# A change to a kernel

A Trainium2 kernel in raw Bass. Each change is traced through the code before it is run; then its result is given, and at the end why.

## The inputs

From the reference program:

~~~python
kernel_name = 'mk_macaron_d1_jaxref_r8_5dbe2b'
~~~

The reference program's inputs, by name, type and shape:

~~~text
L0_attn_hidden_tokens: float32 [8, 512, 128]
L0_attn_W_in: float32 [128, 644]
L0_attn_conv_w: float32 [384, 4]
L0_attn_conv_b: float32 [384]
L0_attn_dt_bias: float32 [4]
L0_attn_A_log: float32 [4]
L0_attn_D_param: float32 [4]
L0_attn_norm_w: float32 [256]
L0_attn_W_out: float32 [256, 128]
L0_attn_rms_w: float32 [128]
L0_attn_mlp_w1: float32 [128, 512]
L0_attn_mlp_b1: float32 [512]
L0_attn_mlp_w2: float32 [512, 128]
L0_attn_mlp_b2: float32 [128]
L0_ffn_ln1_w: float32 [128]
L0_ffn_ln1_b: float32 [128]
L0_ffn_ln2_w: float32 [128]
L0_ffn_ln2_b: float32 [128]
L0_ffn_conv_w: float32 [128, 1, 3]
L0_ffn_attn_w: float32 [128, 384]
L0_ffn_proj_w: float32 [128, 128]
L0_ffn_router_w: float32 [128, 4]
L0_ffn_expert_wv: float32 [4, 128, 1024]
L0_ffn_expert_proj: float32 [4, 512, 128]
~~~

## The kernel

This version passes the check below. Parts that the changes do not touch are left out, as marked.

~~~python
import concourse.bass as bass
from concourse import mybir
from contextlib import ExitStack
F32 = mybir.dt.float32
BF16 = mybir.dt.bfloat16
I32 = mybir.dt.int32
ALU = mybir.AluOpType
ACT = mybir.ActivationFunctionType
AX_X = mybir.AxisListType.X
P = 128
EPS = 1e-5
HEADS, HD = 16, 8
GROUP = 4
GROUPS = HEADS // GROUP
HALF = 64
# ... lines 16 to 18 left out
K_ROWS = ((2, 3, 4), (1, 5), (0,))
MROW = 6 * HD
SHIFTS = 2
KROW = MROW + SHIFTS
STACK_DMAS = 24
# ... lines 24 to 29 stand in the diff
MLP = 512
ATANH_TERMS = 8
PACK = {}
# ... lines 33 to 39 stand in the diff
NO_FILL = ("stats", "norm", "high", "mid", "low", "pv_last", "e_stats", "e_norm", "store", "gather", "combine", "load",
           "conv", "step_size", "BC", "xs", "mh_var", "mh_norm")
FRONT = [("stats",), ("norm",), ("hT",), ("qk", 0), ("qk", 1), ("v",), ("high",), ("mid",), ("low",)]
# ... lines 43 to 53 left out
def expert_steps():
    steps = [("hb", 0)]
    for u in range(UNITS):
        steps += [("gate", u), ("value", u)]
        if u == 0:
# ... lines 59 to 67 stand in the diff
             ("z", 1), ("conv", 1), ("step_size",), ("BC",), ("sums",), ("xs", 0), ("xs", 1), ("xsT", 0), ("xsT", 1), ("BT",), ("G",)]
            + [("decay", j) for j in range(4)] + [("state", j) for j in range(3)] + [("head_decay", j) for j in range(1, 4)]
            + [("Y0",), ("Y1",)]
            + [("sumsq",), ("out",), ("mh_var",), ("mh_norm",), ("hT",)] + [("up", c) for c in range(4)]
            + [("mlp",), ("back",)])
# ... lines 73 to 79 stand in the diff
    if half == 0:
        return row if row < LAG else 2 * row - LAG
    return 2 * row + LAG + 1 if row < rows - LAG else rows + row
def turn(i, rows):
    def steps(stage, row, half=0, first=0, last=None):
        at = ffn(half, row, rows) if stage != "M" else row
        here = 0 <= row < rows
        return [(stage, at, row, half, step) if here else None for step in STEPS[stage][first:last]]
    return [steps("F", i - LAG, 1) + steps("F", i + 1),
            steps("C", i) + steps("C", i - LAG, 1),
            steps("B", i - LAG - 1, 1) + steps("B", i),
            steps("M", i - 1, first=M_CUT) + steps("M", i, last=M_CUT),
            steps("E", i - LAG - 1, 1) + steps("E", i),
# ... lines 93 to 108 stand in the diff
def fills(order):
    pieces, whole, count = {}, {}, [0, 0]
    for _, stage, at, _, _, step in order:
        mine = whole.setdefault((stage, at), {}) if stage in "EM" else pieces.setdefault(at, {})
        if step[0] not in NO_FILL:
# ... lines 114 to 118 left out
    for lane, stage, at, row, half, _ in order:
# ... lines 120 to 122 left out
    assert all(next(stage, None) is None for stage in running.values())
XROWS = 5
def build_program(nc, A):
    NB, T, C = A["x"].shape
    NT = T // P
# ... lines 128 to 133 stand in the diff
        def sb(name, shape, dt=F32):
            return ctx.enter_context(nc.sbuf_tensor(name, shape, dt))
# ... lines 136 to 140 left out
        ident = sb("ident", [P, P])
        identb = sb("identb", [P, P], BF16)
        upto = sb("upto", [P, P])
        after = sb("after", [P, P])
        ones = sb("ones", [P, P])
        spots = sb("spots", [P, 4, P], BF16)
        ramps = sb("ramps", [P, 2, HALF], BF16)
        cosT = sb("cosT", [P, 512])
        sinT = sb("sinT", [P, 512])
# ... lines 150 to 156 stand in the diff
        w1 = sb("w1", [P, MLP])
        w2 = sb("w2", [P, 4, P])
        negA = sb("negA", [P, MH])
        tie = sb("tie", [P, EXPERTS])
# ... lines 161 to 163 left out
        before = sb("before", [P, EXPERTS, EXPERTS, 4])
# ... lines 165 to 167 left out
        def v(name, k=0, n=1):
            a = PACK[name][0] + k
            return vec[:, a:a + n]
        X = [sb(f"x{k}", [P, 4, P]) for k in range(XROWS)]
# ... lines 172 to 184 left out
        high = [sb(f"high{k}", [P, T], BF16) for k in range(2)]
        midl = [sb(f"mid{k}", [P, T], BF16) for k in range(2)]
        low = [sb(f"low{k}", [P, T], BF16) for k in range(2)]
        stk = [[sb(f"stq{k}", [P, 8, T], BF16), sb(f"stk{k}", [P, 8, T], BF16)] for k in range(2)]
# ... lines 189 to 195 left out
        yT = sb("yT", [P, T])
        u1 = [sb(f"u1_{k}", [P, 4, P]) for k in range(2)]
# ... lines 198 to 201 left out
        e_hn = u
# ... lines 203 to 207 left out
        tiles_before = sb("tiles_before", [P, EXPERTS, EXPERTS, 4])
        base = sb("base", [P, EXPERTS])
        place = sb("place", [P, 4, EXPERTS])
        passed = sb("passed", [P, UNITS, EXPERTS - 1])
# ... lines 212 to 222 stand in the diff
        m_pw = sb("m_pw", [P, 4])
        m_r = sb("m_r", [P, 4])
        mu = sb("mu", [P, 4, P])
        uT = sb("uT", [P, T])
# ... lines 227 to 232 left out
        BT = sb("BT", [NS, T])
# ... lines 234 to 254 left out
        ga = [scratch[:, T * k:T * (k + 1)] for k in range(4)]
        gb, gt = ([conv[:, q + k] for k in range(2)] for q in (0, 2))
# ... lines 257 to 266 stand in the diff
            m_gtanh m_ga m_tmp m_x
        """.split()
        s = {n: ctx.enter_context(nc.semaphore(n)) for n in names}
        a_freed = [s[f"a_freed{k}"] for k in range(PAIRS)]
        w_freed = [s[f"w_freed{k}"] for k in range(SINGLES)]
        order = plan(NB)
        a_fill, w_fill = fills(order)
        block = ctx.enter_context(nc.Block())
        def used(eng, freed, steps, fill):
            for slot in range(len(freed)):
                counts = [t // len(freed) + 2 for t in steps if t % len(freed) == slot]
# ... lines 278 to 283 left out
        def w_used(eng, *steps, fill=None):
            used(eng, w_freed, steps, fill)
# ... lines 286 to 292 left out
        def row_ready(eng, row, half):
            if half:
                eng.wait_ge(s["m_x"], row + 1)
            else:
                eng.wait_ge(s["x_loaded"], 16 * (row + 1))
# ... lines 298 to 307 left out
                return [(k - 2, 1, 0, 384), (k - 2, 3, 384, 128)]
            return [(q, 2, 256 * q, 256) for q in range(2)]
# ... lines 310 to 323 stand in the diff
                def stack(side, piece, product):
                    for a in range(2):
                        first = HALF * a + HD * product
                        sp.dma_start(stk[n % 2][side][first:first + HD, :, :],
                                     piece[side][HALF * a:HALF * a + HALF, :]).then_inc(s["a_stacked"], 16)
                for task in FRONT:
                    kind = task[0]
                    if kind == "high" and n >= 2:
                        sp.wait_ge(s["a_filled"], a_fill[n - 2]["exp", GROUPS - 1, TILES - 1] + 1)
# ... lines 333 to 342 stand in the diff
                    if task[0] == "shift":
                        g = task[1]
                        sp.wait_ge(s["a_shiftT"], n * GROUPS + g + 1)
                        for piece in range(SHIFTS):
                            sp.dma_start(stk[n % 2][0][MROW + piece:P:HALF, 2 * g:2 * g + 2, :],
                                         shiftT[GROUP * piece:GROUP * (piece + 1), :]).then_inc(s["a_shifted"], 16)
# ... lines 349 to 355 left out
            def loads_of(n, row, half):
                sp.wait_ge(s["e_scattered"], 64 * (n + 1))
                if n > 0:
                    sp.wait_ge(s["w_filled"], w_fill["E", n - 1]["value", UNITS - 1] + 1)
                sp.dma_start(hb[:], hd[n % 2].rearrange("(u p) c -> p u c", p=P)).then_inc(s["e_loaded"], 16)
                yield
            def gather(n, row, half):
                tiles = od[n % 2].rearrange("(u p) c -> p u c", p=P)
                if n >= 2:
                    sp.wait_ge(s["e_gathered"], 64 * (n - 1))
                for k, (first, last) in enumerate(((0, PART), (PART, UNITS))):
                    w_used(sp, w_fill["E", n]["down", last - 1])
                    sp.dma_start(tiles[:, first:last], ob[:, first:last]).then_inc(s["e_stored"], 16)
                    yield
                yield
                if half:
                    sp.wait_ge(s["e_x"], n + 1)
                    sp.dma_start(out_v[row:row + 1].rearrange("b p j c -> p (b j) c"),
                                 X[row % XROWS][:]).then_inc(s["out_stored"], 16)
                    if row + XROWS < NB:
                        sp.wait_ge(s["out_stored"], 16 * (row + 1))
                        sp.wait_ge(s["x_loaded"], 16 * (row + XROWS))
                        load(row + XROWS)
                yield
            def mamba(i, row, half):
# ... lines 381 to 386 stand in the diff
                sp.dma_start(dst[:], src).then_inc(s["weights_loaded"], 16)
# ... lines 388 to 396 stand in the diff
        def _(pe):
            def transpose4(dst, src, ind):
                for j in range(4):
                    last = pe.transpose(dst(j), src(j), ind)
                return last
            def front(n, row, half):
                for task in FRONT:
# ... lines 404 to 408 left out
                    if kind == "qk":
                        ring, _, _ = p_slot(t)
                        p_used(pe, fill=t)
                    else:
                        flat, _, _ = w_slot(t)
# ... lines 414 to 417 left out
                    elif kind == "qk":
                        side = task[1]
# ... lines 420 to 431 left out
            def core(n, row, half):
# ... lines 433 to 444 left out
                def masked(ring, by_key, blocks, diagonal):
                    at = [2 * diagonal(c, w) // P for _, _, c, w in blocks]
                    for part in range(2):
                        for a in range(2):
                            rows = slice(HALF * a, HALF * a + HALF)
                            bank = ring[:, a, :].rearrange("p (b w) -> p b w", w=HALF)
                            dst = (bank[:, at[0] + part, :] if len(at) == 1 else
# ... lines 452 to 456 left out
                for task in CORE:
# ... lines 458 to 463 left out
                    if paired(task):
                        ring, _, _ = p_slot(t)
                        p_used(pe, fill=t)
                    else:
                        flat, _, _ = w_slot(t)
                        w_used(pe, fill=t)
                    if kind == "max":
                        _, g, k = task
# ... lines 472 to 474 left out
                        for q, j, c, w in max_blocks(k):
                            for a in range(2):
                                rows = slice(HALF * a, HALF * a + MROW)
                                last = pe.matmul(ring[:, a, c:c + w], stq[rows, 2 * g + q, j * P:(j + 1) * P],
                                                 stk_[rows, 2 * g + q, 0:w], start=False, stop=True, skip_group_check=True)
                    elif kind == "shift":
                        g = task[1]
                        pe.wait_ge(s["a_shift"], n * GROUPS + g + 1)
                        dst = flat[0:GROUP * SHIFTS, 0:T // 2].bitcast(BF16)
                        last = transpose4(lambda j: dst[:, j * P:(j + 1) * P], lambda j: shift[:, j, :], identb[:])
                    elif kind == "exp":
                        _, g, k = task
# ... lines 487 to 489 left out
                        for q, kb, c, w in exp_blocks(k):
                            for a in range(2):
                                rows = slice(HALF * a, HALF * a + KROW)
# ... lines 493 to 504 left out
            def back(n, row, half):
                for task in BACK:
# ... lines 507 to 511 left out
                    flat, _, _ = w_slot(t)
                    reads = {("yT",): [("back", GROUPS - 1)], ("proj",): [("yT",)], ("logits",): [("e_hT",)]}.get(task, [])
# ... lines 514 to 540 left out
                    last.then_inc(s["w_filled"], 1)
# ... lines 542 to 547 left out
            def experts(n, row, half):
# ... lines 549 to 551 left out
                expert = []
                for task in EXPERT:
                    t = step.get(task)
                    kind, u = task
                    ring, _, _ = w_slot(t)
# ... lines 557 to 566 stand in the diff
                            pe.wait_ge(s["e_tile"], n + 1)
                            pe.reg_load(numbers, tile_e[n % 2][0:1, :])
                            expert = [pe.snap(number, min_val=0, max_val=EXPERTS - 1) for number in numbers]
                            pe.wait_ge(s["e_loaded"], 16 * (n + 1))
                        for k, tile in enumerate(range(PART * u, min(PART * (u + 1), UNITS))):
# ... lines 572 to 583 stand in the diff
            def mamba(i, row, half):
                step = w_fill["M", i]
                def chunk(ring, w, src, n0, m=P):
                    return pe.matmul(ring, w[:, n0:n0 + m], src[:], start=True, stop=True)
# ... lines 588 to 597 left out
                for task in MAMBA:
# ... lines 599 to 603 left out
                    ring, _, _ = w_slot(t)
                    reads = {"xbc": [step["uT",]], "up": [step["hT",]]}.get(kind, [])
                    if task == ("state", 0):
                        reads = [step["BT",]]
                    elif kind == "Y0":
                        reads = [step["xsT", 0], step["xsT", 1]] + [step["state", j] for j in range(3)]
                    elif kind == "back":
                        reads = [step["mlp",]]
# ... lines 612 to 684 left out
                    last.then_inc(s["w_filled"], 1)
                    yield
            numbers = [pe.alloc_register(f"expert{u}") for u in range(UNITS)]
            pe.wait_ge(s["const_loaded"], 16 * len(loads))
            pe.wait_ge(s["setup_dve2"], 1)
            schedule(order, {"F": front, "C": core, "B": back, "E": experts, "M": mamba, "G": gather, "L": loads_of})
        @block.scalar
# ... lines 692 to 697 stand in the diff
                    if kind == "hT":
                        t = a_fill[n][task]
                        flat, freed, filled = w_slot(t)
                        act.wait_ge(s["w_filled"], filled)
                        act.activation(hT[:, 2:], flat[:], ACT.Identity, scale=v("ln1_w"), bias=v("ln1_b")).then_inc(freed, 1)
                    elif kind == "high":
                        if n > 0:
                            act.wait_ge(s["a_stacked"], n * STACK_DMAS * 16)
# ... lines 706 to 715 stand in the diff
                    act.wait_ge(s["a_pv"], (n * GROUPS + g + 1) * len(PRODUCTS))
                    if g > 0:
# ... lines 718 to 720 left out
                    copy(osb[:], obank[:]).then_inc(s["a_osb"], 1)
                for task in CORE:
                    kind = task[0]
                    if kind in ("shift", "exp"):
                        ring, freed, filled = (p_slot if kind == "exp" else w_slot)(a_fill[n][task])
                        act.wait_ge(s["a_filled" if kind == "exp" else "w_filled"], filled)
                    if kind == "shift":
                        copy(shiftT[:], ring[0:GROUP * SHIFTS, 0:T // 2].bitcast(BF16)).then_inc(s["a_shiftT"], 1)
                        act.wait_ge(s["a_shiftT"], n * GROUPS + task[1] + 1)
                        act.sem_inc(freed, 1)
                    elif kind == "exp":
                        _, g, k = task
# ... lines 733 to 741 left out
            def back(n, row, half):
                for task in BACK:
# ... lines 744 to 749 left out
                    elif kind == "e_hT":
                        act.activation(e_hT[:], flat[:], ACT.Identity, scale=v("ln2_w"), bias=v("ln2_b")).then_inc(freed, 1)
# ... lines 752 to 757 left out
            def experts(n, row, half):
                step = w_fill["E", n]
                for task in EXPERT:
                    t = step.get(task)
                    kind, u = task
                    if t is not None and kind != "value":
                        ring, freed, filled = w_slot(t)
                        act.wait_ge(s["w_filled"], filled)
                    if kind == "hb":
                        first, last = PART * u, min(PART * (u + 1), UNITS)
# ... lines 768 to 778 stand in the diff
                        copy(ob[:, u, :], ring[:, 0:P]).then_inc(freed, 1)
                    yield
            def mamba(i, row, half):
                step = w_fill["M", i]
                for task in MAMBA:
# ... lines 784 to 787 left out
                    if kind in ("uT", "xbc", "z", "sums", "BT", "decay", "head_decay", "hT", "up", "mlp"):
                        act.wait_ge(s["w_filled"], filled)
                    if kind == "uT":
                        copy(uT[:], ring[:]).then_inc(freed, 1)
# ... lines 792 to 847 left out
        def _(pool):
# ... lines 849 to 857 left out
            def core(n, row, half):
                src, mv, rstd = X[row % XROWS], a_mv[n % 2], a_r[n % 2]
# ... lines 860 to 871 left out
            def back(n, row, half):
                for task in BACK:
                    if task[0] == "e_stats":
                        rsqrt(e_r, e_pw, s["e_var"], n + 1, s["e_rstd"])
                    elif task[0] == "rank":
                        pool.wait_ge(s["e_slot"], n + 1)
                        if n >= 2:
                            pool.wait_ge(s["e_loaded"], 16 * (n - 1))
                        else:
                            pool.wait_ge(s["e_zeroed"], 32)
                        for j in range(4):
                            pool.indirect_dma_start(hd[n % 2], bass.IndirectOffsetOnAxis(slot[n % 2][:, j:j + 1], 0),
                                                    e_hn[:, j, :], None).then_inc(s["e_scattered"], 16)
                    yield
            def gather(n, row, half):
                for task in GATHER:
                    if task[0] == "gather":
                        pool.wait_ge(s["e_stored"], 32 * (n + 1))
                        if n > 0:
                            pool.wait_ge(s["e_x"], n)
                        for j in range(4):
                            pool.indirect_dma_start(got[:, j, :], None, od[n % 2],
                                                    bass.IndirectOffsetOnAxis(slot[n % 2][:, j:j + 1], 0)).then_inc(s["e_gathered"], 16)
                    yield
# ... lines 896 to 902 stand in the diff
                for task in MAMBA:
                    t = step.get(task)
# ... lines 905 to 932 left out
                    elif kind == "mh_var":
                        rsqrt(m_r, m_pw, s["m_var3"], i + 1, s["m_rstd3"])
                        pool.tensor_tensor(tmp[:], mh[:], x1[:], ALU.add).then_inc(s["m_tmp"], 1)
# ... lines 936 to 938 left out
            for e in range(EXPERTS):
                pool.memset(tie[:, e:e + 1], float(EXPERTS - e)).then_inc(s["setup_pool"], 1)
# ... lines 941 to 943 left out
            pool.memset(vx[0][:, :, :, HD:HD + 1], 1.0).then_inc(s["setup_pool"], 1)
            pool.memset(vx[1][:, :, :, HD:HD + 1], 1.0).then_inc(s["setup_pool"], 1)
            pool.memset(hb[:].rearrange("p u c -> p (u c)"), 0.0).then_inc(s["setup_pool"], 1)
            pool.memset(before[:].rearrange("p e f k -> p (e f k)"), 0.0).then_inc(s["setup_pool"], 1)
            pool.wait_ge(s["setup_pool"], 14)
            for e in range(1, EXPERTS):
# ... lines 950 to 955 stand in the diff
            def linker(sem, per, n):
                count = [0]
                def link(ins):
                    count[0] += 1
                    ins.then_inc(sem, 1)
                    dve.wait_ge(sem, n * per + count[0])
# ... lines 962 to 970 left out
            def front(n, row, half):
                link, count = linker(s["a_link"], F_LINKS, n)
                src, mv, rstd = X[row % XROWS], a_mv[n % 2], a_r[n % 2]
# ... lines 974 to 989 left out
                for task in FRONT[2:]:
# ... lines 991 to 1005 left out
                    elif kind == "qk":
                        side = task[1]
# ... lines 1008 to 1027 left out
                            dve.tensor_tensor(low[side][:], rqk[side], midl[side][:], ALU.subtract).then_inc(s["a_low"], 1)
# ... lines 1029 to 1037 left out
            def core(n, row, half):
                link, count = linker(s["c_link"], C_LINKS, n)
                for task in CORE:
# ... lines 1041 to 1048 left out
                    if kind == "max":
                        _, g, k = task
# ... lines 1051 to 1075 left out
            def back(n, row, half):
                link, count = linker(s["b_link"], B_LINKS, n)
                for task in BACK:
# ... lines 1079 to 1093 left out
                        dve.tensor_scalar(e_pw[:], e_mv[:, :, 1], EPS, None, ALU.add).then_inc(s["e_var"], 1)
                    elif kind == "e_norm":
                        dve.wait_ge(s["e_rstd"], n + 1)
# ... lines 1097 to 1099 left out
                        last.then_inc(s["e_hn"], 1)
                    elif kind == "logits":
# ... lines 1102 to 1107 left out
                        dve.tensor_tensor(pick[:], lsel[:], lmax[:].unsqueeze(2).to_broadcast([P, 4, EXPERTS]),
                                          ALU.is_equal).then_inc(s["e_pick"], 1)
                    elif kind == "rank":
                        dve.wait_ge(s["setup_rank"], EXPERTS - 1 + UNITS)
# ... lines 1112 to 1117 stand in the diff
                                               starts[:, 0:4].unsqueeze(1).to_broadcast([P, EXPERTS, 4]), ALU.is_gt))
                        link(dve.tensor_tensor(tiles_before[:].rearrange("p e f k -> p e (f k)"),
                                               filled_tiles[:].rearrange("p f k -> p (f k)").unsqueeze(1).to_broadcast([P, EXPERTS, 4 * EXPERTS]),
# ... lines 1121 to 1125 left out
                        link(dve.tensor_reduce(lmax[:], place[:], AX_X, ALU.add))
                        dve.tensor_copy(slot[n % 2][:], lmax[:]).then_inc(s["e_slot"], 1)
# ... lines 1128 to 1133 stand in the diff
            def loads_of(n, row, half):
                yield
            def gather(n, row, half):
                link, count = linker(s["g_link"], G_LINKS, n)
                x = X[row % XROWS][:].rearrange("p j c -> p (j c)")
# ... lines 1139 to 1145 stand in the diff
                        assert count[0] == G_LINKS, count
                    yield
            def experts(n, row, half):
                step = w_fill["E", n]
                if n == 0:
                    weights()
                for task in EXPERT:
                    kind, u = task
# ... lines 1154 to 1160 stand in the diff
                        w_used(dve, step["gate", u])
                        dve.wait_ge(s["w_filled"], filled)
                        dve.tensor_tensor(y_u, y_u, ring[:], ALU.mult).then_inc(freed, 1)
                    yield
            def mamba(i, row, half):
                step, x1 = w_fill["M", i], X[row % XROWS]
                link, count = linker(s["m_link"], M_LINKS, i)
                dve.wait_ge(s["e_x"], ffn(0, i, NB) + 1)
                statistics(link, x1, m_st, m_mv)
                dve.tensor_scalar(m_pw[:], m_mv[:, :, 1], EPS, None, ALU.add).then_inc(s["m_var"], 1)
# ... lines 1171 to 1299 left out
            sc = 0
            def step(ins):
                nonlocal sc
                sc += 1
                ins.then_inc(s["setup_chain"], 1)
            dve.wait_ge(s["const_loaded"], 16 * len(loads))
            dve.tensor_scalar(negA[:], v("A_log", 0, MH), 88.0, None, ALU.min).then_inc(s["setup_dve"], 1)
# ... lines 1307 to 1310 left out
            step(dve.tensor_copy(spots[:].rearrange("p k c -> p (k c)"), scratch[:, 0:4 * P]))
            step(dve.tensor_copy(ramps[:].rearrange("p k c -> p (k c)"), scratch[:, 4 * P:5 * P]))
# ... lines 1313 to 1322 stand in the diff
            dve.wait_ge(s["setup_pool"], 14)
# ... lines 1324 to 1331 stand in the diff
                    step(dve.tensor_scalar(W_out[:, c, :], W_out[:, c, :], v("norm_w", c), None, ALU.mult))
                dve.wait_ge(s["setup_chain"], sc)
                dve.sem_inc(s["setup_weights"], 1)
            schedule(order, {"F": front, "C": core, "B": back, "E": experts, "M": mamba, "G": gather, "L": loads_of})
_WEIGHTS = {"attn_w": "L0_ffn_attn_w", "proj_w": "L0_ffn_proj_w", "wv": "L0_ffn_expert_wv", "ep": "L0_ffn_expert_proj",
            "W_in": "L0_attn_W_in", "W_out": "L0_attn_W_out", "w1": "L0_attn_mlp_w1", "w2": "L0_attn_mlp_w2"}
def packed_vectors(inputs):
# ... lines 1339 to 1341 left out
    def rows(a):
        return np.broadcast_to(a[None, :], (P, a.shape[0]))
    cols = {
# ... lines 1345 to 1348 left out
        "mconv_b": get("L0_attn_conv_b").reshape(3, P).T,
        "dt_bias": rows(get("L0_attn_dt_bias")), "A_log": rows(get("L0_attn_A_log")),
# ... lines 1351 to 1356 stand in the diff
    import numpy as np
    a, d, hp = np.meshgrid(np.arange(2), np.arange(HD), np.arange(HEADS // 2), indexing="ij")
    head = GROUP * (hp // 2) + 2 * a + hp % 2
    return a.reshape(-1), head.reshape(-1), d.reshape(-1)
def attention_weights(w):
    import numpy as np
    _, head, d = channel_order()
    plain, turned = head * HD + d, head * HD + (d + HD // 2) % HD
    return np.concatenate([w[:, plain], w[:, turned], w[:, P + plain], w[:, P + turned], w[:, 2 * P:]], axis=1)
def shape_constants(T):
# ... lines 1367 to 1369 left out
    after = (r[:, None] > r[None, :]).astype(np.float32)
# ... lines 1371 to 1374 left out
    _, _, d = channel_order()
    cos = np.cos(ang).astype(np.float32).T[d]
    sin = (np.sin(ang) * sign).astype(np.float32).T[d]
    row, col = (r % HALF)[:, None], r[None, :]
# ... lines 1379 to 1383 left out
    return np.ascontiguousarray(np.concatenate([np.eye(P, dtype=np.float32), upto, after, cos, sin] + masks, axis=1))
def kernel(**inputs):
# ... lines 1386 to 1393 left out
    A = {k: nc.dram_tensor(f"in_{k}", a.shape, F32, kind="ExternalInput").ap() for k, a in host.items()}
    A["out"] = nc.dram_tensor("out_x", x.shape, F32, kind="ExternalOutput").ap()
# ... lines 1396 to 1398 left out
~~~

## The check

Each version is built for the chip and then run in the instruction-level simulator with its race detector on. The run must end, and the outputs must be finite and agree with the reference within bounds. A version can fail by a data race, a semaphore race, a deadlock, NaN or inf, wrong values, a read of memory that it has not written, or a refusal by the build. The simulator fills memory that was never written with NaN and refuses most reads of bytes that still belong to an earlier tile.

## Change 1, to the kernel above

~~~diff
--- before.py
+++ after.py
@@ -24,6 +24,8 @@
 NEG = -1e30
 EXPERTS, DFF = 4, 512
 UNITS = 7
+YV = 3
+WEIGHTS = 4
 PART = 4
 MH, MP, NS, TAPS = 4, 64, 64, 4
 DIN = MH * MP
@@ -33,7 +35,7 @@
 _at = 0
 for _name, _w in (("ln1_w", 1), ("ln1_b", 1), ("ln2_w", 1), ("ln2_b", 1), ("aconv", 3), ("router", EXPERTS),
                   ("mconv", 3 * TAPS), ("mconv_b", 3), ("dt_bias", MH), ("A_log", MH), ("D", 2),
-                  ("norm_w", 2), ("rms_w", 1), ("b1", 4), ("b2", 1)):
+                  ("norm_w", 2), ("rms_w", 1), ("b1", 4), ("b2", 1), ("lane", 1)):
     PACK[_name] = (_at, _w)
     _at += _w
 PACKED = _at
@@ -59,9 +61,7 @@
             steps.append(("hb", 1))
         if u >= 2:
             steps.append(("down", u - 2))
-        if u >= 1:
-            steps.append(("yT", u - 1))
-    return steps + [("down", UNITS - 2), ("yT", UNITS - 1), ("down", UNITS - 1)]
+    return steps + [("down", UNITS - 2), ("down", UNITS - 1)]
 GATHER = [("store", 0), ("store", 1), ("gather",), ("combine",)]
 def mamba_steps():
     return ([("stats",), ("norm",), ("uT",), ("xbc", 2), ("xbc", 0), ("dt",), ("conv", 2), ("xbc", 1), ("z", 0), ("conv", 0),
@@ -73,7 +73,7 @@
 PAIRS, SINGLES = 2, 3
 CORE, EXPERT, MAMBA = core_steps(), expert_steps(), mamba_steps()
 STEPS = {"F": FRONT, "C": CORE, "B": BACK, "E": EXPERT, "M": MAMBA, "G": GATHER, "L": [("load",)]}
-F_LINKS, C_LINKS, B_LINKS, G_LINKS, M_LINKS = 8, 7, 15, 1, 27
+F_LINKS, C_LINKS, B_LINKS, G_LINKS, M_LINKS = 8, 7, 16, 1, 27
 M_CUT = 10
 LAG = 2
 def ffn(half, row, rows):
@@ -93,16 +93,29 @@
             steps("G", i - LAG - 1, 1) + steps("G", i),
             steps("L", i - LAG - 1, 1) + steps("L", i)]
 ORDER = (
-    "13213211321312312131231123132103113103113013163101313011314031414314031431401431431401431431431414314314143143"
-    "14314143143144441241524141241210215121215012151016110114414014414140144141441041441410541441414041414144141441"
-    "415115115131331333133313"
+    "00000000011111111111111111111111111111111111111111111111122220222020604404444044404444054440444444455533333333"
+    "33131311313131131311313131131311313131131311313113131311313113131311313113131311313122220222020604404444044404"
+    "44405444044444445553333333333131311313131131311313103113103113013131013130113103113103131013131013131311313113"
+    "13131131311212112121021121210121101611011414014414140141414104141414051414140414141414141415115115131331333133"
+    "31313213211321312312131231123132103113103113013163101313011314031413410314314013413410134134143114314314131431"
+    "43141314314441214521412412102151212150121510161101141401441414014141410414141405141414041414141414141511511513"
+    "13313331333131321321132131231213123112313210311310311301316310131301131403141341031431401341341013413414311431"
+    "43141314314314131431444121452141241210215121215012151016110114140144141401414141041414140514141404141414141414"
+    "15115115131331333133313132132113213123121312311231321031131031130131631013130113140314134103143140134134101341"
+    "34143114314314131431431413143144412145214124121021512121501215101611011414014414140141414104141414051414140414"
+    "14141414141511511513133133313331313213211321312312131231123132103113103113013163101313011314031413410314314013"
+    "41341013413414311431431413143143141314314441214521412412102151212150121510161101141401441414014141410414141405"
+    "14141404141414141414151151151313313331333131321321132131231213123112313210311310311301316310131301131403141341"
+    "03143140134134101341341431143143141314314314131431444121452141241212151212151215116111141414414141414141414141"
+    "45141414414141414141415115115131331333133313323232323232323320330330363033034034340343403434034344343434343434"
+    "34344411451414111511151151111111111111111111111111111111111112222222200060040440440440444444444444411451414111"
+    "51115115111111111111111111111111111111111111222222226444444444444444444444544555"
 )
 def plan(rows):
-    out = []
-    for i in range(-1, rows + LAG + 1):
-        lanes = [iter(lane) for lane in turn(i, rows)]
-        out += [(lane, *step) for lane in map(int, ORDER) if (step := next(lanes[lane])) is not None]
-        assert all(next(lane, None) is None for lane in lanes)
+    turns = [turn(i, rows) for i in range(-1, rows + LAG + 1)]
+    lanes = [iter([step for steps in turns for step in steps[lane] if step is not None]) for lane in range(len(turns[0]))]
+    out = [(lane, *next(lanes[lane])) for lane in map(int, ORDER)]
+    assert all(next(lane, None) is None for lane in lanes)
     return out
 def paired(task):
     return task[0] in ("qk", "max", "exp")
@@ -128,6 +141,7 @@
     assert C == P and NT == 4
     x_v = A["x"].rearrange("b (j p) c -> b p j c", p=P)
     out_v = A["out"].rearrange("b (j p) c -> b p j c", p=P)
+    wv_rows = A["wv"].rearrange("e c n -> (e c) n")
     hd = [nc.dram_tensor(f"hd{k}", [UNITS * P, C], F32, kind="Internal").ap() for k in range(2)]
     od = [nc.dram_tensor(f"od{k}", [UNITS * P, C], F32, kind="Internal").ap() for k in range(2)]
     with ExitStack() as ctx:
@@ -150,7 +164,7 @@
         vec = sb("vec", [P, PACKED])
         attn_w = sb("attn_w", [P, 5 * P])
         proj_w = sb("proj_w", [P, P])
-        wv = sb("wv", [P, EXPERTS, 2 * DFF])
+        wv = [sb(f"wv{k}", [P, 2 * DFF]) for k in range(WEIGHTS)]
         ep = sb("ep", [P, EXPERTS, 4, P])
         W_in = sb("W_in", [P, 2 * DIN + 2 * NS + MH])
         W_out = sb("W_out", [P, 2, P])
@@ -212,11 +226,12 @@
         tile_at = sb("tile_at", [P, UNITS])
         slot = [sb(f"slot{k}", [P, 4], I32) for k in range(2)]
         tile_e = [sb(f"tile_e{k}", [P, UNITS], I32) for k in range(2)]
+        row_at = sb("row_at", [P, UNITS])
+        w_row = [sb(f"w_row{k}", [P, UNITS], I32) for k in range(2)]
         hb = sb("hb", [P, UNITS, P])
         got = sb("got", [P, 4, P])
         hTd = hb[:].rearrange("p u c -> p (u c)")
-        yv = [sb(f"yv{k}", [P, T]) for k in range(2)]
-        yaT = [sb(f"yaT{k}", [P, T]) for k in range(2)]
+        yv = [sb(f"yv{k}", [P, T]) for k in range(YV)]
         ob = sb("ob", [P, UNITS, P])
         m_st = sb("m_st", [P, 4, 6])
         m_mv = sb("m_mv", [P, 4, 2])
@@ -257,10 +272,10 @@
         mlT = zs[1]
         names = """
             setup_chain const_loaded attn_w_loaded weights_loaded setup_weights setup_pool
-            setup_dve setup_act setup_dve2 setup_rank x_loaded out_stored a_link c_link b_link
+            setup_dve setup_ones setup_act setup_dve2 setup_rank x_loaded out_stored a_link c_link b_link
             a_mid_copied a_u a_var a_rstd a_hn a_cT a_rope a_high a_mid a_low a_stacked a_shift a_shiftT
             a_shifted a_pv a_osb a_filled a_freed0 a_freed1 g_link
-            e_var e_rstd e_hn e_pick e_slot e_tile e_zeroed e_scattered e_loaded e_tanh
+            e_var e_rstd e_hn e_pick e_slot e_tile e_row e_weights e_zeroed e_scattered e_loaded e_tanh
             e_stored e_gathered e_x w_filled w_freed0 w_freed1 w_freed2
             m_link m_var m_rstd m_u m_conv m_ctanh m_xs m_BC m_ztanh m_dtexpin m_dtexp m_a m_MV
             m_Xw m_Lg m_Ce m_yd m_gT m_gq m_var2 m_rstd2 m_mh m_ssq m_var3 m_rstd3 m_hn
@@ -310,14 +325,11 @@
         loads = [(ident, A["consts"][:, 0:P]), (upto, A["consts"][:, P:2 * P]), (after, A["consts"][:, 2 * P:3 * P]),
                  (cosT, A["consts"][:, 3 * P:3 * P + 512]), (sinT, A["consts"][:, 3 * P + 512:3 * P + 1024]),
                  (vec, A["packed"]), (scratch[:, 0:5 * P], A["consts"][:, 3 * P + 1024:])]
-        wloads = [(wv, A["wv"].rearrange("e c n -> c e n")),
-                  (ep, A["ep"].rearrange("e (k f) c -> f e k c", f=P)), (W_in, A["W_in"]),
+        wloads = [(ep, A["ep"].rearrange("e (k f) c -> f e k c", f=P)), (W_in, A["W_in"]),
                   (W_out, A["W_out"].rearrange("(k f) c -> f k c", f=P)), (w1, A["w1"]),
                   (w2, A["w2"].rearrange("(k f) c -> f k c", f=P))]
         @block.sync
         def _(sp):
-            for dst, src in loads:
-                sp.dma_start(dst[:], src).then_inc(s["const_loaded"], 16)
             def load(row):
                 sp.dma_start(X[row % XROWS][:], x_v[row:row + 1].rearrange("b p j c -> p (b j) c")).then_inc(s["x_loaded"], 16)
             def front(n, row, half):
@@ -333,10 +345,14 @@
                     if kind in ("high", "mid", "low"):
                         piece, ready, which = {"high": (high, s["a_high"], 0), "mid": (midl, s["a_mid_copied"], 1),
                                                "low": (low, s["a_low"], 2)}[kind]
-                        for side in range(2):
+                        for side in range(2 if n > 0 else 1):
                             sp.wait_ge(ready, 2 * n + side + 1)
                             for product in (Q_ROWS, K_ROWS)[side][which]:
                                 stack(side, piece, product)
+                    if kind == "low" and n == 0:
+                        for later in range(2, XROWS):
+                            sp.wait_ge(s["x_loaded"], 16 * later)
+                            load(later)
                     yield
             def core(n, row, half):
                 for task in CORE:
@@ -381,6 +397,8 @@
                 for _ in MAMBA:
                     yield
             load(0)
+            for dst, src in loads:
+                sp.dma_start(dst[:], src).then_inc(s["const_loaded"], 16)
             sp.dma_start(attn_w[:], A["attn_w"]).then_inc(s["attn_w_loaded"], 16)
             sp.dma_start(proj_w[:], A["proj_w"]).then_inc(s["attn_w_loaded"], 16)
             for dst, src in wloads:
@@ -388,9 +406,9 @@
             sp.wait_ge(s["setup_pool"], 14)
             for k in range(2):
                 sp.dma_start(hd[k].rearrange("(u p) c -> p u c", p=P), hb[:]).then_inc(s["e_zeroed"], 16)
-            for row in range(1, XROWS):
-                sp.wait_ge(s["x_loaded"], 16 * row)
-                load(row)
+            sp.wait_ge(s["x_loaded"], 16)
+            load(1)
+            sp.wait_ge(s["setup_ones"], 2)
             schedule(order, {"F": front, "C": core, "B": back, "E": experts, "M": mamba, "G": gather, "L": loads_of})
             sp.wait_ge(s["out_stored"], 16 * NB)
         @block.tensor
@@ -557,10 +575,8 @@
                     reads = []
                     if kind == "gate" and u in (0, PART):
                         reads = [step["hb", u // PART]]
-                    elif kind == "yT":
+                    elif kind == "down":
                         reads = [step["value", u]]
-                    elif kind == "down":
-                        reads = [step["yT", u]]
                     w_used(pe, *reads, fill=t)
                     if kind == "hb":
                         if u == 0:
@@ -572,12 +588,15 @@
                             last = pe.transpose(ring[:, k * P:(k + 1) * P], hb[:, tile, :], ident[:])
                     elif kind in ("gate", "value"):
                         o = DFF if kind == "value" else 0
-                        last = pe.matmul(ring[:], hTd[:, u * P:(u + 1) * P], wv[:, expert[u], o:o + DFF], start=True, stop=True)
-                    elif kind == "yT":
-                        last = transpose4(lambda j: ring[:, j * P:(j + 1) * P], lambda j: yv[u % 2][:, j * P:(j + 1) * P], ident[:])
+                        weights = wv[(n * UNITS + u) % WEIGHTS]
+                        if kind == "gate":
+                            pe.wait_ge(s["e_weights"], 16 * (n * UNITS + u + 1))
+                        for c in range(DFF // P):
+                            last = pe.matmul(ring[:, c * P:(c + 1) * P], weights[:, o + c * P:o + (c + 1) * P],
+                                             hTd[:, u * P:(u + 1) * P], start=True, stop=True)
                     elif kind == "down":
                         for k in range(4):
-                            last = pe.matmul(ring[:, 0:P], yaT[u % 2][:, k * P:(k + 1) * P], ep[:, expert[u], k, :],
+                            last = pe.matmul(ring[:, 0:P], yv[u % YV][:, k * P:(k + 1) * P], ep[:, expert[u], k, :],
                                              start=(k == 0), stop=(k == 3))
                     last.then_inc(s["w_filled"], 1)
                     yield
@@ -692,6 +711,12 @@
         def _(act):
             def copy(dst, src):
                 return act.activation(dst, src, ACT.Copy)
+            def stack_keys(piece, which):
+                for product in K_ROWS[which]:
+                    for a in range(2):
+                        first = HALF * a + HD * product
+                        act.dma_start(stk[0][1][first:first + HD, :, :],
+                                      piece[1][HALF * a:HALF * a + HALF, :]).then_inc(s["a_stacked"], 16)
             def front(n, row, half):
                 for task in FRONT:
                     kind = task[0]
@@ -706,10 +731,20 @@
                         for side in range(2):
                             act.wait_ge(s["a_rope"], 2 * n + side + 1)
                             copy(high[side][:], rqk[side]).then_inc(s["a_high"], 1)
+                        if n == 0:
+                            act.wait_ge(s["setup_ones"], 2)
+                            act.wait_ge(s["a_high"], 2)
+                            stack_keys(high, 0)
                     elif kind == "mid":
                         for side in range(2):
                             act.wait_ge(s["a_mid"], 2 * n + side + 1)
                             copy(midl[side][:], rqk[side]).then_inc(s["a_mid_copied"], 1)
+                        if n == 0:
+                            act.wait_ge(s["a_mid_copied"], 2)
+                            stack_keys(midl, 1)
+                    elif kind == "low" and n == 0:
+                        act.wait_ge(s["a_low"], 2)
+                        stack_keys(low, 2)
                     yield
             def core(n, row, half):
                 def copy_out(g):
@@ -768,11 +803,9 @@
                         act.activation(hTd[:, first * P:last * P], ring[:, 0:(last - first) * P], ACT.Identity,
                                        scale=v("ln2_w"), bias=v("ln2_b")).then_inc(freed, 1)
                     elif kind == "gate":
-                        if u >= 2:
-                            w_used(act, step["yT", u - 2])
-                        act.activation(yv[u % 2][:], ring[:], ACT.Tanh).then_inc(s["e_tanh"], 1)
-                    elif kind == "yT":
-                        copy(yaT[u % 2][:], ring[:]).then_inc(freed, 1)
+                        if u >= YV:
+                            act.wait_ge(s["w_filled"], step["down", u - YV] + 1)
+                        act.activation(yv[u % YV][:], ring[:], ACT.Tanh, scale=0.5).then_inc(s["e_tanh"], 1)
                     elif kind == "down":
                         if n > 0 and u == 0:
                             act.wait_ge(s["e_stored"], 32 * n)
@@ -896,7 +929,19 @@
             def loads_of(n, row, half):
                 yield
             def experts(n, row, half):
-                for _ in EXPERT:
+                def fetch(u):
+                    m = n * UNITS + u
+                    if m >= WEIGHTS:
+                        pool.wait_ge(s["w_filled"], w_fill["E", (m - WEIGHTS) // UNITS]["value", (m - WEIGHTS) % UNITS] + 1)
+                    pool.indirect_dma_start(wv[m % WEIGHTS][:], None, wv_rows,
+                                            bass.IndirectOffsetOnAxis(w_row[n % 2][:, u:u + 1], 0)).then_inc(s["e_weights"], 16)
+                for kind, u in EXPERT:
+                    if (kind, u) == ("hb", 0):
+                        pool.wait_ge(s["e_row"], n + 1)
+                        for first in range(WEIGHTS - 1):
+                            fetch(first)
+                    elif kind == "value" and u + WEIGHTS - 1 < UNITS:
+                        fetch(u + WEIGHTS - 1)
                     yield
             def mamba(i, row, half):
                 step, x1 = w_fill["M", i], X[row % XROWS]
@@ -950,6 +995,9 @@
                 pool.memset(before[:, e, 0:e, :].rearrange("p f k -> p (f k)"), float(P)).then_inc(s["setup_rank"], 1)
             for k in range(UNITS):
                 pool.memset(starts[:, k:k + 1], float(k * P)).then_inc(s["setup_rank"], 1)
+            pool.wait_ge(s["setup_rank"], EXPERTS - 1 + UNITS)
+            for k in range(2):
+                pool.memset(stk[k][1][:].rearrange("p h t -> p (h t)"), 1.0).then_inc(s["setup_ones"], 1)
             schedule(order, {"F": front, "C": core, "B": back, "E": experts, "M": mamba, "G": gather, "L": loads_of})
         @block.vector
         def _(dve):
@@ -1112,6 +1160,7 @@
                         if n >= 2:
                             dve.wait_ge(s["e_gathered"], 64 * (n - 1))
                             dve.wait_ge(s["w_filled"], w_fill["E", n - 2]["value", UNITS - 1] + 1)
+                            dve.wait_ge(s["e_weights"], 16 * UNITS * (n - 1))
                         total = flat[:, 0:EXPERTS]
                         rank = flat[:, EXPERTS:5 * EXPERTS].rearrange("p (j e) -> p j e", e=EXPERTS)
                         link(dve.tensor_tensor(filled_tiles[:], total.unsqueeze(2).to_broadcast([P, EXPERTS, 4]),
@@ -1128,6 +1177,8 @@
                         link(dve.tensor_tensor(passed[:], starts[:].unsqueeze(2).to_broadcast([P, UNITS, EXPERTS - 1]),
                                                base[:, 1:EXPERTS].unsqueeze(1).to_broadcast([P, UNITS, EXPERTS - 1]), ALU.is_ge))
                         link(dve.tensor_reduce(tile_at[:], passed[:], AX_X, ALU.add))
+                        link(dve.tensor_scalar(row_at[:], tile_at[:], float(P), v("lane"), ALU.mult, ALU.add))
+                        dve.tensor_copy(w_row[n % 2][:], row_at[:]).then_inc(s["e_row"], 1)
                         dve.tensor_copy(tile_e[n % 2][:], tile_at[:]).then_inc(s["e_tile"], 1)
                         assert count[0] == B_LINKS, count
                     yield
@@ -1139,7 +1190,9 @@
                 for task in GATHER:
                     if task[0] == "combine":
                         dve.wait_ge(s["e_gathered"], 64 * (n + 1))
-                        link(dve.tensor_tensor(got[:], got[:], u1[n % 2][:], ALU.add))
+                        flat_got, flat_u1 = (a[:].rearrange("p j c -> p (j c)") for a in (got, u1[n % 2]))
+                        link(dve.scalar_tensor_tensor(out=flat_got, in0=flat_got, scalar=0.5, in1=flat_u1, op0=ALU.mult,
+                                                      op1=ALU.add))
                         dve.scalar_tensor_tensor(out=x, in0=got[:].rearrange("p j c -> p (j c)"), scalar=0.5, in1=x, op0=ALU.mult,
                                                  op1=ALU.add).then_inc(s["e_x"], 1)
                         dve.wait_ge(s["e_x"], n + 1)
@@ -1154,7 +1207,7 @@
                     if kind == "value":
                         ring, freed, filled = w_slot(step[task])
                         gate_ring, gate_freed, _ = w_slot(step["gate", u])
-                        y_u = yv[u % 2][:]
+                        y_u = yv[u % YV][:]
                         dve.wait_ge(s["e_tanh"], n * UNITS + u + 1)
                         dve.scalar_tensor_tensor(out=y_u, in0=y_u, scalar=1.0, in1=gate_ring[:], op0=ALU.add,
                                                  op1=ALU.mult).then_inc(gate_freed, 1)
@@ -1313,10 +1366,6 @@
             step(dve.tensor_scalar(v("mconv", 0, 12), v("mconv", 0, 12), 0.5, None, ALU.mult))
             step(dve.tensor_scalar(v("mconv_b", 0, 3), v("mconv_b", 0, 3), 0.5, None, ALU.mult))
             step(dve.tensor_scalar(v("b1", 0, 4), v("b1", 0, 4), 0.5, None, ALU.mult))
-            dve.wait_ge(s["setup_chain"], sc)
-            for a in range(2):
-                for k in range(2):
-                    step(dve.memset(stk[k][1][HALF * a + 32:HALF * (a + 1)], 1.0))
             dve.wait_ge(s["setup_act"], 1)
             step(dve.tensor_scalar(negA[:], negA[:], -1.0, None, ALU.mult))
             dve.wait_ge(s["setup_chain"], sc)
@@ -1324,8 +1373,6 @@
             dve.sem_inc(s["setup_dve2"], 1)
             def weights():
                 dve.wait_ge(s["weights_loaded"], 16 * len(wloads))
-                for e in range(EXPERTS):
-                    step(dve.tensor_scalar(wv[:, e, 0:DFF], wv[:, e, 0:DFF], 0.5, None, ALU.mult))
                 step(dve.tensor_scalar(W_in[:, 0:DIN], W_in[:, 0:DIN], 0.5, None, ALU.mult))
                 step(dve.tensor_scalar(w1[:], w1[:], v("rms_w"), 0.5, ALU.mult, ALU.mult))
                 for c in range(2):
@@ -1351,6 +1398,7 @@
         "D": np.repeat(get("L0_attn_D_param"), MP).reshape(2, P).T,
         "norm_w": get("L0_attn_norm_w").reshape(2, P).T, "rms_w": get("L0_attn_rms_w")[:, None],
         "b1": get("L0_attn_mlp_b1").reshape(4, P).T, "b2": get("L0_attn_mlp_b2")[:, None],
+        "lane": np.arange(P, dtype=np.float32)[:, None],
     }
     return np.ascontiguousarray(np.concatenate([cols[name] for name in PACK], axis=1))
 def channel_order():
~~~

### Trace

1. Hunks in order.
 - Constants: `YV = 3`, `WEIGHTS = 4`; PACK gains `lane` (1 column).
 - `expert_steps` loses all `yT` steps. `B_LINKS` goes from 15 to 16. `ORDER` becomes one full string and `plan` flattens the lanes over all turns.
 - `wv_rows` is a DRAM view (e c) n. `wv` becomes four [128, 1024] tiles. New tiles are `row_at` and `w_row[2]`; `yv` gets three tiles and `yaT` goes. New semaphores are `setup_ones`, `e_row`, `e_weights`.
 - SP: five `wloads`; `load(0)` first; rows 2 to 4 are loaded in front 0 at "low"; front 0 stacks only side 0; a wait on `setup_ones`.
 - PE: gate/value become four 128-column matmuls giving transposed output; down reads `yv`.
 - ACT: `stack_keys` DMAs for n = 0; Tanh with scale 0.5; a wait on `down` u-3.
 - Pool: `fetch` by indirect DMA; ones memsets of `stk[k][1]`.
 - DVE: an `e_weights` wait in rank, `row_at`/`w_row`, the 0.5 in combine, setup memsets and `wv` scaling removed.
 - Host: `lane` = 0..127.

2. Expert algebra. Before, the gate half of `wv` was halved, so the product was (1+tanh(g/2))·(g/2)·v. Now `ACT.Tanh, scale=0.5` gives tanh(g/2) and the DVE forms (1+tanh)·g·v, twice the old value. `down` is linear, and combine applies `scalar=0.5` to `got` before adding `u1`. The values agree.

3. Layout. `lhsT = weights[:, o+cP:o+(c+1)P]` and `rhs = hTd[:, uP:(u+1)P]`, so chunk c of the ring is [feature, token]. `down` uses `yv[:, kP:(k+1)P]` as lhsT, [feature, token], against `ep[:, expert, k, :]`, giving [token, C]. That is what the removed transposes produced. Four `start=True` matmuls share a 2 KiB bank; the Trainium skill says `first_mm` clears bits and leaves data, and no chunk is accumulated onto later. This is sound.

4. Are `yv` slots reused too early? Gate 3 writes `yv[0]` after `w_filled` reaches `step["down", 0] + 1`; gate 6 waits on down 3. At the next n, gate 0 rewrites `yv[0]`, last read by down 6 of n-1; ACT itself copied that down's ring to `ob`, after its `w_filled` wait. `down` reads `yv` after `reads = [step["value", u]]`, released by the DVE's `.then_inc(freed, 1)`. Closed.

5. Indices. `tile_at` counts at most 3 passed bases; 3·128+127 = 511, the last of the 512 rows of `wv_rows`. `lane` is in `vec`, covered by the DVE's `const_loaded` wait at setup. One added `link` makes `B_LINKS` 16. The DVE increments `e_row` on the `w_row` copy, and Pool waits `e_row >= n + 1`. Rewriting `w_row[n % 2]` waits on `e_weights >= 16 * UNITS * (n - 1)`, meant to cover the fetches of n-2.

6. Ones in the keys. The removed DVE memsets filled partitions 32..63 and 96..127; Pool now fills the whole tile twice, after `setup_rank`. SP waits `setup_ones >= 2` before `schedule`, and ACT waits it before `stack_keys`, so no stacking DMA overtakes the memset. PE reaches these bytes behind stacking DMAs that follow it; its exact `a_stacked` wait is in a left-out line.

7. `a_stacked` at n = 0: six K products × two halves on ACT make 12 DMAs. SP does side 0, and `STACK_DMAS = 24` leaves 12 for it. ACT waits `a_high >= 2`, `a_mid_copied >= 2`, `a_low >= 2` before the matching DMA, so the sources are written. At n = 1 ACT waits for `a_stacked` at 384 before new `high` data, and SP's next stacking needs that `a_high`. The total is a full barrier.

8. X loads. `load(1)` follows `x_loaded >= 16`. In front 0, later = 2 waits 32, 3 waits 48, 4 waits 64. One load is in flight at a time, so each count names one DMA. The later reload also waits `16 * (row + XROWS)` first.

9. Can Pool deadlock? `fetch(u + 3)` at value u waits for value u-1, an earlier step. At `hb` of n = 1, m = 7, 8, 9 wait for values 3, 4, 5 of n = 0, also earlier. Gate 3 needs fetch 3, issued at value 0. There is no cycle here. The left-out lines do not allow a check of ORDER's full count; the assert in `plan` would catch leftovers.

10. Is `wv` overwritten while read? Slot m%4 is refilled after `w_filled` of value m-4, the last matmul reading it. Closed on the write-after-read side.

11. Does the read-after-write side hold? At `hb` of n = 0 Pool runs `for first in range(WEIGHTS - 1): fetch(first)`: three indirect DMAs, into `wv[0]`, `wv[1]`, `wv[2]`, each `.then_inc(s["e_weights"], 16)`, with no wait for an earlier one's completion (m < 4 skips even the `w_filled` wait). PE's gate 0 waits `e_weights >= 16`. Those 16 may be 10 from fetch 0 and 6 from fetch 1. The Trainium skill's DMA page says each of the 16 engines posts its own +1 when it finishes, and that two in-flight DMAs on one semaphore can satisfy the wait before the earlier has landed. It asks for one semaphore per in-flight slot.

12. Does a shared Pool queue restore the order? The same page says that nothing orders DMAs across the 16 engines, and completion is not FIFO. Fetch 1 and fetch 2 have nothing between them and fetch 0.

13. A middle trip: at value 0, `fetch(3)` is issued while 1 and 2 may be in flight; gate 1 waits 32, gate 2 waits 48, each with later fetches pending. The last fetch, u = 6, has only earlier ones pending, so 112 is a total until fetches of n = 1 begin. Those wait on values 3 to 5 only, so fetch m = 7 may overlap fetch 6 and blur gate 6's wait too.

14. Weighing. Arithmetic, slots, indices and setup ordering hold. The first fault met is gate 0's wait on `e_weights`: increments of different in-flight fetches can meet it, on every schedule, since the fetches are issued back to back. Its consequence is a possible read of `wv[0]` before the data lands, but the ambiguous wait itself comes first. The forecast is a semaphore race on `e_weights`; the remaining doubt is whether the detector treats same-queue Pool DMAs as ordered.

Verdict before the run: it fails with a semaphore race (chance of passing: 27 in 100).

### Result

The version failed with a semaphore race.

~~~text
SemaphoreRace: PE (I-1455) waits for semaphore $143 e_weights >= 16, which can be met by Pool (I-18430) (incremented it to 16) and also by Pool (I-18439) (incremented it to 64): on hardware the wait may pass after either.
~~~

## Trying a fix

Step 11 found it. The wait for 16 is gate 0's; the increment to 16 is fetch 0's, and the one to 64 is fetch 3's, which step 13 puts in flight too. Each `wv` slot needs its own semaphore, in the DVE's rank wait as well.

~~~diff
--- before.py
+++ after.py
@@ -276,5 +276,6 @@
             a_mid_copied a_u a_var a_rstd a_hn a_cT a_rope a_high a_mid a_low a_stacked a_shift a_shiftT
             a_shifted a_pv a_osb a_filled a_freed0 a_freed1 g_link
-            e_var e_rstd e_hn e_pick e_slot e_tile e_row e_weights e_zeroed e_scattered e_loaded e_tanh
+            e_var e_rstd e_hn e_pick e_slot e_tile e_row e_weights0 e_weights1 e_weights2 e_weights3
+            e_zeroed e_scattered e_loaded e_tanh
             e_stored e_gathered e_x w_filled w_freed0 w_freed1 w_freed2
             m_link m_var m_rstd m_u m_conv m_ctanh m_xs m_BC m_ztanh m_dtexpin m_dtexp m_a m_MV
@@ -285,4 +286,5 @@
         a_freed = [s[f"a_freed{k}"] for k in range(PAIRS)]
         w_freed = [s[f"w_freed{k}"] for k in range(SINGLES)]
+        e_weights = [s[f"e_weights{k}"] for k in range(WEIGHTS)]
         order = plan(NB)
         a_fill, w_fill = fills(order)
@@ -591,5 +593,5 @@
                         weights = wv[(n * UNITS + u) % WEIGHTS]
                         if kind == "gate":
-                            pe.wait_ge(s["e_weights"], 16 * (n * UNITS + u + 1))
+                            pe.wait_ge(e_weights[(n * UNITS + u) % WEIGHTS], 16 * ((n * UNITS + u) // WEIGHTS + 1))
                         for c in range(DFF // P):
                             last = pe.matmul(ring[:, c * P:(c + 1) * P], weights[:, o + c * P:o + (c + 1) * P],
@@ -935,5 +937,5 @@
                         pool.wait_ge(s["w_filled"], w_fill["E", (m - WEIGHTS) // UNITS]["value", (m - WEIGHTS) % UNITS] + 1)
                     pool.indirect_dma_start(wv[m % WEIGHTS][:], None, wv_rows,
-                                            bass.IndirectOffsetOnAxis(w_row[n % 2][:, u:u + 1], 0)).then_inc(s["e_weights"], 16)
+                                            bass.IndirectOffsetOnAxis(w_row[n % 2][:, u:u + 1], 0)).then_inc(e_weights[m % WEIGHTS], 16)
                 for kind, u in EXPERT:
                     if (kind, u) == ("hb", 0):
@@ -1161,5 +1163,6 @@
                             dve.wait_ge(s["e_gathered"], 64 * (n - 1))
                             dve.wait_ge(s["w_filled"], w_fill["E", n - 2]["value", UNITS - 1] + 1)
-                            dve.wait_ge(s["e_weights"], 16 * UNITS * (n - 1))
+                            for k in range(WEIGHTS):
+                                dve.wait_ge(e_weights[k], 16 * (((n - 1) * UNITS - k + WEIGHTS - 1) // WEIGHTS))
                         total = flat[:, 0:EXPERTS]
                         rank = flat[:, EXPERTS:5 * EXPERTS].rearrange("p (j e) -> p j e", e=EXPERTS)
~~~

Fetch m waits for value m-4, which PE issues after gate m-4 has waited for that slot's earlier fetch, so one slot never has two fetches in flight. Later increments are therefore ordered after those that the gate and rank waits counted. For seven fetches the slot counts are 2, 2, 2 and 1. Three more semaphores should fit. What remains is a second fault hidden by the first, perhaps around `a_stacked` or in left-out lines. Chance of passing: 83 in 100.

The patched version passed the check.

The run confirms that the race is gone and no second fault appears, so the worry over `a_stacked` did not come true; the patched version was not run on a chip. The patch cures the fault, at the price of three more semaphores, and keeps all three prefetches. The rank loop over `e_weights[k]` repeats order that the `w_filled` wait for value 6 of n-2 already gives. The printed lines show no other place to mend.

## Why change 1 failed

The rule is in the Trainium skill's DMA page: each of the 16 engines posts its own +1, so two DMAs in flight on one semaphore can fill the count before the earlier has landed. Before the change `wv` was loaded once, and the DVE waited for the total, `16 * len(wloads)`. On a chip, PE is exposed to reading `wv[0]` before its data lands; no chip run shows it.

The trace in hindsight. The forecast was right, and step 11 decided it. Step 6 is false in "fills the whole tile twice": the loop makes one memset on each of two tiles, `stk[0][1]` and `stk[1][1]`. Step 13 says fetch(3) is issued "while 1 and 2 may be in flight"; fetch 0 may be too. The result settles step 14's doubt for this wait: the detector does not take these Pool DMAs' increments of `e_weights` as ordered. Step 13 is also false in "Those wait on values 3 to 5 only" and in fetch 7 blurring gate 6's wait: fetch 7 follows `pool.wait_ge(s["e_row"], n + 1)`, and the DVE raises `e_row` to 2 in its `back` steps of n = 1, which `ORDER` places after all expert steps of n = 0, so after the DVE has waited for value 6 and gate 6's wait has passed. Step 6 (PE's `a_stacked` wait) and step 9 (ORDER's count) rested on left-out lines.

To carry over. When a change prefetches into several slots by DMA, check that no wait below the total counts a semaphore shared by fetches still in flight, unless the later increments are ordered after those that the wait counted; one semaphore per slot, with the refill held behind the slot's last reader, removes the ambiguity.
